# A change to a kernel

A Trainium2 kernel in raw Bass. Each change is traced through the code before it is run; then its result is given, and at the end why.

## The inputs

From the reference program:

~~~python
kernel_name = 'mk_adaln_ffn_d1_seqx_r4_5651e8'
_drawn_inputs = setup_inputs
def setup_inputs(seed: int=0):
    np.random.seed(seed)
    _w = jnp.asarray
    def _rec_inputs():
        import jax
        import jax.numpy as jnp
        _rk = jax.random.key(seed)
        x = 7.22e-05 + 1 * jax.random.normal(jax.random.fold_in(_rk, 1), (8, 512, 256), jnp.float32)
        _lenS = 512 - jax.random.randint(jax.random.fold_in(_rk, 7), (8,), 0, max(1, 512 // 4) + 1, jnp.int32)
        _lenS2 = 512 - jax.random.randint(jax.random.fold_in(_rk, 8), (8,), 0, max(1, 512 // 4) + 1, jnp.int32)
        cond_2048 = 0.997298 + 0.498944 * jax.random.normal(jax.random.fold_in(_rk, 11), (8, 512), jnp.float32)
        return (x, cond_2048)
    x, cond_2048 = _rec_inputs()
    def _L0_cond_setup():
        import jax, jax.numpy as jnp
        import numpy as np
        EPS_IN = 1e-05
        EPS_DM = 1e-08
        def _dcoef(weight, style):
            return jax.lax.rsqrt(jnp.einsum('oi,bi->bo', jnp.square(weight), jnp.square(style)) + EPS_DM)
        key = jax.random.key(seed)
        ks = jax.random.split(key, 7)
        B, S, H = (8, 256, 256)
        lim = 1.0 / np.sqrt(H)
        u = lambda k, shp: jax.random.uniform(k, shp, jnp.float32, -lim, lim)
        return {'x': jax.random.normal(ks[0], (B, S, H), jnp.float32), 'q_weight': u(ks[1], (H, H)), 'k_weight': u(ks[2], (H, H)), 'v_weight': u(ks[3], (H, H)), 'w_weight': u(ks[4], (H, H)), 'u_weight': u(ks[5], (H, H)), 'styles': jax.random.normal(ks[6], (B, 2 * H), jnp.float32) * 0.5 + 1.0, 'num_heads': 16}
    _L0_cond_all = _L0_cond_setup()
    _L0_cond_in = {k: v for k, v in _L0_cond_all.items() if k in ('q_weight', 'k_weight', 'v_weight', 'w_weight', 'u_weight')}
    del _L0_cond_all
    def _L0_ffn_setup():
        import jax, jax.numpy as jnp
        import numpy as np
        INT8_MAX = 127.0
        def _absmax_scale(x, axes):
            amax = jnp.max(jnp.abs(x), axis=axes, keepdims=True)
            return jnp.maximum(amax, 1e-12) / INT8_MAX
        key = jax.random.key(seed)
        k1, k2 = jax.random.split(key)
        lhs = jax.random.normal(k1, (4, 2048, 256), dtype=jnp.float32)
        rhs = jax.random.normal(k2, (256, 256), dtype=jnp.float32)
        return {'lhs': lhs, 'rhs': rhs}
    _L0_ffn_all = _L0_ffn_setup()
    _L0_ffn_in = {k: v for k, v in _L0_ffn_all.items() if k in ('rhs',)}
    del _L0_ffn_all
    return {'x': x, 'cond_2048': cond_2048, 'L0_cond_q_weight': _L0_cond_in['q_weight'], 'L0_cond_k_weight': _L0_cond_in['k_weight'], 'L0_cond_v_weight': _L0_cond_in['v_weight'], 'L0_cond_w_weight': _L0_cond_in['w_weight'], 'L0_cond_u_weight': _L0_cond_in['u_weight'], 'L0_ffn_rhs': _L0_ffn_in['rhs']}
def setup_inputs(seed=0):
    import zlib
    import numpy as np
    out = dict(_drawn_inputs(seed))
    spreads = {}
    factors = {}
    for name, (base, spread) in spreads.items():
        noise = np.random.default_rng([zlib.crc32(name.encode()), seed]).standard_normal(out[name].shape)
        drawn = base * np.exp(spread * noise) if base else spread * noise
        out[name] = jnp.asarray(drawn.astype(out[name].dtype))
    for name, factor in factors.items():
        out[name] = (out[name] * factor).astype(out[name].dtype)
    return out
~~~

## The kernel

This version passes the check below. Parts that the changes do not touch are left out, as marked.

~~~python
from contextlib import ExitStack
import concourse.bass as bass
from concourse import mybir
F32 = mybir.dt.float32
F32R = mybir.dt.float32r
BF16 = mybir.dt.bfloat16
I32 = mybir.dt.int32
ALU = mybir.AluOpType
ACT = mybir.ActivationFunctionType
AX = mybir.AxisListType
P = 128
INT8_MAX = 127.0
MAGIC = 1.5 * 2.0 ** 23
EPS_NORM, EPS_DEMOD, EPS_AMAX = 1e-5, 1e-8, 1e-12
SAFE_SCORE = 60.0
Q_PARTS = (0, 0, 1)
K_PARTS = (0, 1, 0)
PART_PRODUCTS = ((0, 0), (0, 1), (1, 0))
WQ, WK, WV, WW, WU = range(5)
class Tally:
    def __init__(self):
        self.count = 0
def step_fills(t, last):
    a, z, y = t + 1, t - 1, t - 2
    if t == 0:
        return [[("v", t, 1), ("v", t, 2)],
                [("v", t, 3), ("xt", a, 0), ("xt", a, 1)],
                [("q", a, 0), ("k", a, 0)],
                [("on", t, 0), ("rhs", 0, 0), ("q", a, 1)],
                [("k", a, 1)],
                [("on", t, 1), ("fold", a, 0), ("rhs", 0, 1)],
                [("norms", a, 0)],
                [("v", a, 0), ("on", t, 2), ("rhs", 0, 2)]]
    if t == last:
        return [[("v", t, 1), ("v", t, 2), ("on", z, 3)],
                [("v", t, 3), ("ot", z, 0), ("ot", z, 1)],
                [("ffn", y, 0), ("y", z, 0)],
                [("ffn", y, 1), ("on", t, 0), ("y", z, 1)],
                [("yqt", z, 0)],
                [("on", t, 1), ("yqt", z, 1)],
                [("ffn", z, 0)],
                [("on", t, 2), ("ffn", z, 1)]]
    ffn = [[("ffn", y, n)] if y >= 0 else [] for n in range(2)]
    return [[("v", t, 1), ("v", t, 2), ("on", z, 3)],
            [("v", t, 3), ("xt", a, 0), ("xt", a, 1)],
            [("ot", z, 0), ("q", a, 0), ("k", a, 0)],
            [("ot", z, 1), ("on", t, 0), ("q", a, 1)],
            ffn[0] + [("k", a, 1), ("y", z, 0)],
            ffn[1] + [("on", t, 1), ("fold", a, 0)],
            [("yqt", z, 0), ("y", z, 1), ("norms", a, 0)],
            [("v", a, 0), ("on", t, 2), ("yqt", z, 1)]]
def adaln_ffn_kernel(nc, x, cond, wq, wk, wv, ww, wu, rhs, out):
    B, S, H = x.shape
    NH, D = 16, H // 16
    KT = S // P
    HC = H // P
    G = NH // 4
    HG = P // D
    NB = len(Q_PARTS)
    BIAS = NB * D
    ROWS = BIAS + 2
    HALF = P // 2
    NP = NH // 2
    GP = NP // HC
    DV = 32
    ROUNDS = G * KT
    UNITS = 2 * ROUNDS
    SUPER = ROUNDS // 2
    RING = 3
    NW = 3
    M_USES = NH * KT + 1
    STACK = 2 * 2 * NB * 16
    SHIFT = 2 * 2 * 16
    ORDER = ([("cond", 0, 0)] + [("weight", 0, m) for m in range(5)] + [("sums", 0, 0)]
             + [("xt", 0, 0), ("xt", 0, 1), ("rows", 0, 0), ("rows", 0, 1)]
             + [("q", 0, 0), ("k", 0, 0), ("q", 0, 1), ("fold", 0, 0), ("k", 0, 1), ("norms", 0, 0), ("v", 0, 0)])
    PROLOGUE_USES = len(ORDER)
    USES_BY = []
    for t in range(B):
        for fill in step_fills(t, B - 1):
            ORDER += fill
        USES_BY.append(len(ORDER))
    ORDER += ([("on", B - 1, 3), ("ot", B - 1, 0), ("ot", B - 1, 1), ("y", B - 1, 0), ("y", B - 1, 1)]
              + [("yqt", B - 1, 0), ("yqt", B - 1, 1), ("ffn", B - 1, 0), ("ffn", B - 1, 1)])
    USE = {key: n for n, key in enumerate(ORDER)}
    assert len(USE) == len(ORDER)
    const_dram = nc.dram_tensor("const_dram", (2, 2, NP, S), F32).ap()
    rows_dram = nc.dram_tensor("rows_dram", (B, 3, H), F32).ap()
    ctx = ExitStack()
    with ctx:
        def sb(name, shape, dt=F32):
            return ctx.enter_context(nc.sbuf_tensor(name, shape, dt))
        def sem(name):
            return ctx.enter_context(nc.semaphore(name))
        ident = sb("ident", [P, P])
        ones = sb("ones", [P, P])
        head_ones = sb("head_ones", [P, 32], BF16)
        half = sb("half", [P, 1])
        wv_nat = sb("wv_nat", [P, HC, H])
        w_out_t = sb("w_out_t", [P, 2, HC, H])
        qk_w = sb("qk_w", [P, 2, 2, HC, H], F32R)
        vs_w = sb("vs_w", [P, 2, HC, 2 * H], F32R)
        rhs_q = sb("rhs_q", [P, HC, H], BF16)
        rhs_amax = sb("rhs_amax", [P, HC])
        rhs_scale = sb("rhs_scale", [P, HC])
        rhs_inv = sb("rhs_inv", [P, HC])
        rhs_scale_row = sb("rhs_scale_row", [P, H])
        cond_t = sb("cond_t", [P, 2 * HC, B])
        cond_sq = sb("cond_sq", [P, 2 * HC, B])
        demod = sb("demod", [P, 5 * HC, B])
        demod_sum = sb("demod_sum", [P, 5 * HC, B])
        demod_t = sb("demod_t", [P, 5 * HC, B])
        cols = sb("cols", [P, B, 4])
        x_sb = sb("x_sb", [P, KT, H])
        rows = sb("rows", [P, 4, H])
        stats = sb("stats", [P, KT, 6])
        mv = sb("mv", [P, KT, 2])
        var_eps = sb("var_eps", [P, KT])
        rstd = sb("rstd", [P, KT])
        x_t = sb("x_t", [P, 2, HC, S], F32R)
        parts = sb("parts", [P, 4, 2, S], F32R)
        squares = sb("squares", [P, 4, S], BF16)
        norm_max = sb("norm_max", [P, 1])
        norm_row = sb("norm_row", [1, P])
        norm_prod = sb("norm_prod", [1, 2, HG])
        bound = sb("bound", [1, 1])
        flag = sb("flag", [1, 1], I32)
        wv_scaled = sb("wv_scaled", [P, HC, H])
        w_demod = sb("w_demod", [P, 2, HC, H])
        skip = sb("skip", [P, 2, KT, H])
        v_aug = sb("v_aug", [P, KT, NH, DV])
        q_stack = sb("q_stack", [P, 2, NP, S], F32R)
        k_stack = sb("k_stack", [P, 2, NP, S], F32R)
        row_max = sb("row_max", [P, KT, NH])
        shift = sb("shift", [NH, 2, S], F32R)
        probs = sb("probs", [P, RING, 4, S])
        o_t = sb("o_t", [P, G, S])
        probs_flat = probs[:, :, :, :].rearrange("p r j t -> p (r j t)")
        w_sq = probs_flat[:, 0:5 * HC * H].rearrange("p (m c i) -> p m c i", m=5, c=HC)
        const_rows = probs_flat[0:2 * NP, 5 * HC * H:5 * HC * H + 2 * S].rearrange("h (j t) -> h j t", j=2)
        cond_nat = probs_flat[0:B, 5 * HC * H + 2 * S:5 * HC * H + 2 * S + 2 * H]
        qkv_t = o_t[:, :, :].rearrange("p g t -> p (g t)")[:, 0:3 * HC * H].rearrange(
            "p (m c o) -> p m c o", m=3, c=HC)
        w_t = [qkv_t[:, m, :, :] for m in range(3)] + [w_out_t[:, m, :, :] for m in range(2)]
        inv_den = sb("inv_den", [P, KT, 4])
        o_nat = sb("o_nat", [P, KT, H])
        o_t2 = sb("o_t2", [P, 2, HC, S // 2])
        y_q = o_t2[:, :, :, :].rearrange("p i c t -> p (i c t)").rearrange("p (k o) -> p k o", k=KT)
        x_res = sb("x_res", [P, KT, H])
        res = sb("res", [P, KT, H])
        amax = sb("amax", [P, KT])
        y_scale = sb("y_scale", [P, 2, KT])
        y_inv = sb("y_inv", [P, KT])
        demod_rows = o_nat[:, :, :].rearrange("p k h -> p (k h)")[0:B, 0:3 * H].rearrange(
# ... lines 155 to 163 left out
        scores = ctx.enter_context(nc.psum_tensor("scores", [P, 4, S], F32))
        o_acc = ctx.enter_context(nc.psum_tensor("o_acc", [P, S], F32))
        work = ctx.enter_context(nc.psum_tensor("work", [P, NW, S], F32))
# ... lines 167 to 196 left out
            def load_x(a):
                sp.dma_start(x_sb[:, :, :], x[a].rearrange("(k p) h -> p k h", p=P)).then_inc(x_loaded, 16)
                sp.dma_start(rows[:, 0, :], cond[a, 0:H].partition_broadcast(P)).then_inc(style_loaded, 16)
            def load_rows(a):
                sp.dma_start(rows[:, 1:4, :], rows_dram[a].partition_broadcast(P)).then_inc(rows_loaded, 16)
            def load_residual(z):
                sp.dma_start(x_res[:, :, :], x[z].rearrange("(k p) h -> p k h", p=P)).then_inc(res_loaded, 16)
            def wait(semaphore, value):
                sp.wait_ge(semaphore, value)
                sp.sem_inc(spare, 1)
            def zero_shift(par):
                for e in range(2):
                    sp.dma_start(q_stack[e * HALF + BIAS:e * HALF + ROWS, par, :, :].bitcast(F32), const_dram[0]
                                 ).then_inc(zero_loaded[par], 16)
# ... lines 211 to 284 left out
        def _(pool):
            nc.gpsimd.memset(ident[:, :], 0.0).then_inc(pool_setup, 1)
            pool.wait_ge(pool_setup, 1)
            nc.gpsimd.affine_select(out=ident[:, :], in_=ident[:, :], compare_op=ALU.not_equal, fill=1.0, base=0,
                                    pattern=[[-1, P]], channel_multiplier=1).then_inc(const_ready, 1)
            nc.gpsimd.memset(half[:, :], -0.5).then_inc(pool_setup, 1)
# ... lines 291 to 300 left out
            def inverse_root(a):
                pool.wait_ge(var_ready, a + 1)
                nc.gpsimd.tensor_tensor(rstd[:, :], var_eps[:, :], half[:, :].broadcast_to([P, KT]), ALU.pow
                                        ).then_inc(rstd_ready, 1)
# ... lines 305 to 329 left out
            def scale_values(a):
                for c in range(HC):
                    last = nc.gpsimd.tensor_scalar(wv_scaled[:, c, :], wv_nat[:, c, :], cols[:, a, 2 + c:3 + c],
                                                   None, ALU.mult)
                last.then_inc(wvs_ready, 1)
            def demodulate_output(b):
                pool.wait_ge(rows_loaded, b * 16 + 16)
                for c in range(HC):
                    last = nc.gpsimd.tensor_tensor(w_demod[:, b % 2, c, :], w_t[WW][:, c, :], rows[:, 2, :], ALU.mult)
                last.then_inc(wd_ready, 1)
            def square(a, n):
                pool.wait_ge(hi_ready, a * 4 + (n + 1))
                nc.gpsimd.tensor_tensor(squares[:, n, :], parts[:, n, 0, :], parts[:, n, 0, :], ALU.mult
                                        ).then_inc(squares_ready, 1)
            def add_residual(z):
                pool.wait_ge(res_loaded, z * 16 + 16)
                for i in range(2):
                    two = slice(2 * i, 2 * i + 2)
                    pool.wait_ge(res_ready, z * 2 + (i + 1))
                    nc.gpsimd.tensor_tensor(res[:, two, :], res[:, two, :], x_res[:, two, :], ALU.add
                                            ).then_inc(res_added, 1)
            def store(z):
                pool.wait_ge(res_added, z * 2 + 2)
                pool.sem_inc(spare, 1)
                nc.gpsimd.dma_start(out[z].rearrange("(k p) h -> p k h", p=P), res[:, :, :]).then_inc(pool_stored, 16)
# ... lines 355 to 381 left out
        def _(act):
# ... lines 383 to 391 left out
            def high_part(a, n):
                use = USE[("k" if n % 2 else "q", a, n // 2)]
                act.wait_ge(work_ready, use + 1)
                if a > 0:
                    act.wait_ge(stack_loaded[n // 2], a * STACK)
                elif n == 0:
                    act.wait_ge(cols_ready, 2)
                scale = cols[:, a, n // 2:n // 2 + 1] if n % 2 == 0 else 1.0
                nc.scalar.activation(parts[:, n, 0, :], work[:, use % NW, :], ACT.Copy, scale=scale
                                     ).then_inc(hi_ready, 1)
            def exponentials(r):
                for u in (2 * r, 2 * r + 1):
                    act.wait_ge(st_ready, u + 1)
                    if u % 2 == 0 and r >= RING:
                        act.wait_ge(pv_done, r - RING + 1)
                    pair = 2 * (u % 2)
                    nc.scalar.activation(probs[:, r % RING, pair:pair + 2, :], scores[:, pair:pair + 2, :],
                                         ACT.Exp).then_inc(exp_done, 1)
            def save_o(group):
                act.wait_ge(pv_done, KT * (group + 1))
                if group >= G:
                    act.wait_ge(work_ready, USE[("on", group // G - 1, group % G)] + 1)
                nc.scalar.activation(o_t[:, group % G, :], o_acc[:, :], ACT.Copy).then_inc(o_saved, 1)
            for n in range(4):
# ... lines 416 to 445 left out
        def _(dve):
            chain, taken = Tally(), Tally()
            def link(instruction):
                instruction.then_inc(dve_step, 1)
                chain.count += 1
                dve.wait_ge(dve_step, chain.count)
            def ready(*key):
                use = USE[key]
                assert use == taken.count, key
                taken.count += 1
                dve.wait_ge(work_ready, use + 1)
                return work[:, use % NW, :]
            def split(hi, lo, value):
                link(nc.vector.tensor_copy(hi, value))
                link(nc.vector.tensor_tensor(lo, value, hi, ALU.subtract))
            def modulate(a):
                dve.wait_ge(x_loaded, a * 16 + 16)
                dve.wait_ge(style_loaded, a * 16 + 16)
                link(nc.vector.tensor_tensor(x_sb[:, :, :], x_sb[:, :, :],
                                             rows[:, 0, :].unsqueeze(1).broadcast_to([P, KT, H]), ALU.mult))
            def measure():
                for k in range(KT):
                    last = nc.vector.bn_stats(stats[:, k, :], x_sb[:, k, :])
                link(last)
                dve.sem_inc(spare, 1)
                for k in range(KT):
                    last = nc.vector.bn_aggr(mv[:, k, :], stats[:, k, :])
                link(last)
                nc.vector.tensor_scalar(var_eps[:, :], mv[:, :, 1], EPS_NORM, None, ALU.add).then_inc(var_ready, 1)
            def normalise_x(a):
                dve.wait_ge(rstd_ready, a + 1)
                for k in range(KT):
                    last = nc.vector.tensor_scalar(x_sb[:, k, :], x_sb[:, k, :], mv[:, k, 0:1], rstd[:, k:k + 1],
                                                   ALU.subtract, ALU.mult)
                last.then_inc(xn_ready, 1)
            def features(a, c):
                split(x_t[:, 0, c, :], x_t[:, 1, c, :], ready("xt", a, c))
                dve.sem_inc(work_freed, 1)
                dve.sem_inc(xt_ready, 1)
# ... lines 485 to 499 left out
            def skip_matrix(a):
                bank = ready("fold", a, 0).rearrange("p (c o) -> p c o", c=HC)
                split(vs_w[:, 0, :, H:2 * H], vs_w[:, 1, :, H:2 * H], bank)
                dve.sem_inc(work_freed, 1)
                dve.sem_inc(fold_ready, 1)
            def v_and_skip(b, k):
                both = ready("v", b, k)
                if k == 0:
                    dve.wait_ge(rows_loaded, b * 16 + 16)
                nc.vector.tensor_tensor(v_aug[:, k, :, 0:D], both[:, 0:H].rearrange("p (h d) -> p h d", d=D),
                                        rows[:, 1, :].rearrange("p (h d) -> p h d", d=D), ALU.mult)
                nc.vector.tensor_tensor(skip[:, b % 2, k, :], both[:, H:2 * H], rows[:, 3, :], ALU.mult
                                        ).then_inc(v_ready, 1)
                dve.wait_ge(v_ready, b * KT + (k + 1))
                dve.sem_inc(work_freed, 1)
            def largest_norms(a):
                dve.wait_ge(norms_summed, a + 1)
                nc.vector.reduce_max(norm_max[:, :], work[:, USE[("norms", a, 0)] % NW, :], AX.X
                                     ).then_inc(norms_ready, 1)
            def bound_flag(a):
                link(nc.vector.tensor_copy(norm_row[:, :], ready("norms", a, 0)[0:1, 0:P]))
                dve.sem_inc(work_freed, 1)
                by_group = norm_row[:, :].rearrange("o (g w) -> o g w", g=HC)
                link(nc.vector.tensor_tensor(norm_prod[:, :, :], by_group[:, :, 0:HG], by_group[:, :, 32:32 + HG],
                                             ALU.mult))
                link(nc.vector.tensor_reduce(bound[:, :], norm_prod[:, :, :], AX.XY, ALU.max))
                if a > 0:
                    dve.wait_ge(m_ready, a * M_USES)
                    dve.wait_ge(shift_loaded, a * SHIFT)
                nc.vector.tensor_scalar(flag[:, :], bound[:, :], SAFE_SCORE * SAFE_SCORE, None, ALU.is_le
                                        ).then_inc(flag_ready, 1)
# ... lines 531 to 551 left out
            def normalise(z, g):
                o = ready("on", z, g).rearrange("p (q h e) -> p q h e", q=KT, e=DV)
                link(nc.vector.reciprocal(inv_den[:, :, :], o[:, :, :, D]))
                link(nc.vector.tensor_tensor(
                    o_nat[:, :, g * 4 * D:(g + 1) * 4 * D].rearrange("p q (h d) -> p q h d", d=D), o[:, :, :, 0:D],
                    inv_den[:, :, :].unsqueeze(3).broadcast_to([P, KT, 4, D]), ALU.mult))
                dve.sem_inc(on_ready, 1)
                dve.sem_inc(work_freed, 1)
            def output_features(z, i):
                link(nc.vector.tensor_copy(o_t2[:, i, :, :], ready("ot", z, i).rearrange("p (c t) -> p c t", c=HC)))
                dve.sem_inc(ot_ready, 1)
                dve.sem_inc(work_freed, 1)
            def quantise(z, i):
                two = slice(2 * i, 2 * i + 2)
                y, scale = y_q[:, two, :], y_scale[:, z % 2, two]
                link(nc.vector.tensor_tensor(y, ready("y", z, i).rearrange("p (k o) -> p k o", k=2),
                                             skip[:, z % 2, two, :], ALU.add))
                dve.sem_inc(work_freed, 1)
                link(nc.vector.tensor_reduce(amax[:, two], y, AX.X, ALU.max, apply_absolute_value=True))
                link(nc.vector.tensor_scalar(scale, amax[:, two], EPS_AMAX, 1.0 / INT8_MAX, ALU.max, ALU.mult))
                link(nc.vector.reciprocal(y_inv[:, two], scale))
                for k in range(2):
                    last = nc.vector.tensor_scalar(y_q[:, 2 * i + k, :], y[:, k, :], y_inv[:, 2 * i + k:2 * i + k + 1],
                                                   -INT8_MAX, ALU.mult, ALU.max)
                link(last)
                nc.vector.tensor_scalar(y_q[:, two, :], y_q[:, two, :], INT8_MAX, MAGIC, ALU.min, ALU.add
                                        ).then_inc(yq_ready, 1)
            def integers(z, i):
                link(nc.vector.tensor_scalar(y_qt[:, :, 2 * i * P:2 * (i + 1) * P],
                                             ready("yqt", z, i).rearrange("p (c t) -> p c t", c=HC), MAGIC, None,
                                             ALU.subtract))
                dve.sem_inc(yqt_ready, 1)
                dve.sem_inc(work_freed, 1)
            def product(z, i):
                if i == 0 and z > 0:
                    dve.wait_ge(pool_stored, z * 16 + 16)
                bank = ready("ffn", z, i)
                for k in range(2):
                    q = 2 * i + k
                    last = nc.vector.scalar_tensor_tensor(res[:, q, :], bank[:, k * H:(k + 1) * H],
                                                          y_scale[:, z % 2, q:q + 1], rhs_scale_row[:, :],
                                                          ALU.mult, ALU.mult)
                link(last)
                dve.sem_inc(work_freed, 1)
                dve.sem_inc(res_ready, 1)
            def right_features():
                link(nc.vector.tensor_copy(rhs_t[:, :, :], ready("rhs", 0, 0).rearrange("p (c k) -> p c k", c=HC)))
                dve.sem_inc(work_freed, 1)
                link(nc.vector.tensor_reduce(rhs_amax[:, :], rhs_t[:, :, :], AX.X, ALU.max, apply_absolute_value=True))
                link(nc.vector.tensor_scalar(rhs_scale[:, :], rhs_amax[:, :], EPS_AMAX, 1.0 / INT8_MAX,
                                             ALU.max, ALU.mult))
                link(nc.vector.reciprocal(rhs_inv[:, :], rhs_scale[:, :]))
                for c in range(HC):
                    link(nc.vector.tensor_scalar(rhs_t[:, c, :], rhs_t[:, c, :], rhs_inv[:, c:c + 1], -INT8_MAX,
                                                 ALU.mult, ALU.max))
                link(nc.vector.tensor_scalar(rhs_t[:, :, :], rhs_t[:, :, :], INT8_MAX, MAGIC, ALU.min, ALU.add))
                for c in range(HC):
                    last = nc.vector.tensor_scalar(rhs_diag[:, c, :], ident[:, :], rhs_scale[:, c:c + 1], None, ALU.mult)
                last.then_inc(rhs_ready, 1)
            def right_integers():
                nc.vector.tensor_scalar(rhs_q[:, :, :], ready("rhs", 0, 1).rearrange("p (c o) -> p c o", c=HC), MAGIC,
                                        None, ALU.subtract).then_inc(work_freed, 1)
            def right_scales():
                nc.vector.tensor_copy(rhs_scale_row[:, :], ready("rhs", 0, 2)[:, 0:H]).then_inc(work_freed, 1)
            link(nc.vector.memset(head_ones[:, :], 0.0))
            dve.wait_ge(const_ready, 2)
            with nc.allow_low_precision("sums of zeros and one 1"):
                link(nc.vector.tensor_reduce(head_ones[:, 0:HG].rearrange("p (e r) -> p e r", e=2),
                                             ident[:, :].rearrange("p (e d r) -> p e r d", e=2, d=D), AX.X, ALU.add))
            link(nc.vector.tensor_copy(cond_t[:, :, :], ready("cond", 0, 0)[:, 0:2 * HC * B].rearrange(
                "p (c b) -> p c b", b=B)))
            dve.sem_inc(work_freed, 1)
            link(nc.vector.tensor_tensor(cond_sq[:, :, :], cond_t[:, :, :], cond_t[:, :, :], ALU.mult))
            for m in range(5):
                dst = w_t[m].rearrange("p c o -> p (c o)")
                src = ready("weight", 0, m)
                if m in (WQ, WK):
                    dst = dst.rearrange("p (k e d r) -> p e k d r", e=2, d=D, r=GP)
                    src = src.rearrange("p (k r e d) -> p e k d r", e=2, d=D, r=GP)
                    nc.vector.tensor_copy(dst[:, 0], src[:, 0])
                    nc.vector.tensor_copy(dst[:, 1], src[:, 1]).then_inc(wt_ready, 1)
                else:
                    nc.vector.tensor_copy(dst, src).then_inc(wt_ready, 1)
                dve.wait_ge(wt_ready, m + 1)
                dve.sem_inc(work_freed, 1)
            modulate(0)
            measure()
            split(qk_w[:, 0, WQ, :, :], qk_w[:, 1, WQ, :, :], w_t[WQ])
            normalise_x(0)
            link(nc.vector.tensor_scalar(demod_sum[:, :, :],
                                         ready("sums", 0, 0)[:, 0:5 * HC * B].rearrange("p (c b) -> p c b", b=B),
                                         EPS_DEMOD, None, ALU.add))
            dve.sem_inc(work_freed, 1)
            dve.sem_inc(demod_summed, 1)
            dve.wait_ge(root_ready, 1)
            nc.vector.reciprocal(demod[:, :, :], demod[:, :, :]).then_inc(inverse_ready, 1)
            for c in range(HC):
                features(0, c)
            split(qk_w[:, 0, WK, :, :], qk_w[:, 1, WK, :, :], w_t[WK])
            dve.sem_inc(k_split, 1)
            link(nc.vector.tensor_copy(demod_rows[:, 0:2, :],
                                       ready("rows", 0, 0)[0:B, :].rearrange("b (m o) -> b m o", m=2)))
            dve.sem_inc(work_freed, 1)
            link(nc.vector.tensor_copy(demod_rows[:, 2, :], ready("rows", 0, 1)[0:B, 0:H]))
            dve.sem_inc(work_freed, 1)
            dve.sem_inc(demod_rows_ready, 1)
            split(vs_w[:, 0, :, 0:H], vs_w[:, 1, :, 0:H], w_t[WV])
            low_part(0, 0)
            low_part(0, 1)
            low_part(0, 2)
            skip_matrix(0)
            low_part(0, 3)
            largest_norms(0)
            bound_flag(0)
            v_and_skip(0, 0)
            row_shift(0)
            modulate(1)
            measure()
            normalise_x(1)
            for t in range(B):
                a, z, y = t + 1, t - 1, t - 2
                v_and_skip(t, 1)
                v_and_skip(t, 2)
                if z >= 0:
                    normalise(z, 3)
                v_and_skip(t, 3)
                if t == B - 1:
                    output_features(z, 0)
                    output_features(z, 1)
                    product(y, 0)
                    quantise(z, 0)
                    product(y, 1)
                    normalise(t, 0)
                    quantise(z, 1)
                    integers(z, 0)
                    normalise(t, 1)
                    integers(z, 1)
                    product(z, 0)
                    normalise(t, 2)
                    product(z, 1)
                    break
                features(a, 0)
                features(a, 1)
                if z >= 0:
                    output_features(z, 0)
                low_part(a, 0)
                low_part(a, 1)
                if z >= 0:
                    output_features(z, 1)
                normalise(t, 0)
                if t == 0:
                    right_features()
                low_part(a, 2)
                if a + 1 < B:
                    modulate(a + 1)
                if y >= 0:
                    product(y, 0)
                low_part(a, 3)
                if z >= 0:
                    quantise(z, 0)
                if y >= 0:
                    product(y, 1)
                normalise(t, 1)
                skip_matrix(a)
                if t == 0:
                    right_integers()
                if a + 1 < B:
                    measure()
                if z >= 0:
                    integers(z, 0)
                    quantise(z, 1)
                largest_norms(a)
                bound_flag(a)
                v_and_skip(a, 0)
                normalise(t, 2)
                if t == 0:
                    right_scales()
                if z >= 0:
                    integers(z, 1)
                row_shift(a)
                if a + 1 < B:
                    normalise_x(a + 1)
            normalise(B - 1, 3)
            for n in range(2):
                taken.count += 1
            for i in range(2):
                dve.wait_ge(ot_ready, 2 * (B - 1) + i + 1)
                dve.sem_inc(work_freed, 1)
            quantise(B - 1, 0)
            quantise(B - 1, 1)
            for i in range(2):
                taken.count += 1
                dve.wait_ge(yqt_ready, 2 * (B - 1) + i + 1)
                dve.sem_inc(work_freed, 1)
            product(B - 1, 0)
            product(B - 1, 1)
        @block.tensor
        def _(pe):
            def transpose(dst, src, rows=P):
                return nc.tensor.transpose(dst, src, ident[0:rows, 0:rows])
            def claim(*key):
                use = USE[key]
                if use >= NW:
                    pe.wait_ge(work_freed, use - NW + 1)
                return work[:, use % NW, :]
            def scores_of(r):
                t, g, kt = r // ROUNDS, r % ROUNDS // KT, r % KT
                if r % ROUNDS == 0:
                    pe.wait_ge(zero_loaded[t % 2], (t // 2 + 1) * 32)
                    pe.wait_ge(shift_loaded, t * SHIFT + SHIFT)
                    pe.wait_ge(ones_loaded, 64)
                if r % (ROUNDS // HC) == 0:
                    pe.wait_ge(stack_loaded[r % ROUNDS // (ROUNDS // HC)], t * STACK + STACK)
                for u in (2 * r, 2 * r + 1):
                    if u >= 2:
                        pe.wait_ge(exp_done, u - 1)
                    for e in range(2):
                        top = e * HALF
                        last = nc.tensor.matmul(scores[:, 2 * (u % 2) + e, :],
                                                k_stack[top:top + ROWS, t % 2, 2 * g + u % 2, kt * P:(kt + 1) * P],
                                                q_stack[top:top + ROWS, t % 2, 2 * g + u % 2, :], start=True, stop=True)
                    last.then_inc(st_ready, 1)
            def values_of(r):
                t, g, kt = r // ROUNDS, r % ROUNDS // KT, r % KT
                if g == 0:
                    pe.wait_ge(v_ready, t * KT + kt + 1)
                if kt == 0 and r > 0:
                    pe.wait_ge(o_saved, r // KT)
                pe.wait_ge(exp_done, 2 * r + 2)
                for j in range(4):
                    last = nc.tensor.matmul(o_acc[DV * j:DV * (j + 1), :], v_aug[:, kt, 4 * g + j, :],
                                            probs[:, r % RING, j, :], start=(kt == 0), stop=(kt == KT - 1))
                last.then_inc(pv_done, 1)
            def x_transposed(a, c):
                if c == 0:
                    pe.wait_ge(xn_ready, a + 1)
                bank = claim("xt", a, c)
                for k in range(KT):
                    last = transpose(bank[:, k * P:(k + 1) * P], x_sb[:, k, c * P:(c + 1) * P])
                last.then_inc(work_ready, 1)
            def projected(kind, a, g):
                if kind == "q" and g == 0:
                    pe.wait_ge(xt_ready, a * 2 + 2)
                if kind == "k" and a == 0 and g == 0:
                    pe.wait_ge(k_split, 1)
                bank = claim(kind, a, g)
                m = WQ if kind == "q" else WK
                operands = [(qk_w[:, i, m, c, g * P:(g + 1) * P], x_t[:, j, c, :])
                            for c in range(HC) for i, j in PART_PRODUCTS]
                for n, (lhs, right) in enumerate(operands):
                    last = nc.tensor.matmul(bank, lhs, right, start=(n == 0), stop=(n == len(operands) - 1))
                last.then_inc(work_ready, 1)
            def skip_matrix(a):
                pe.wait_ge(wvs_ready, a + 1)
                bank = claim("fold", a, 0)
                for hc in range(HC):
                    for c in range(HC):
                        last = nc.tensor.matmul(bank[:, hc * H:(hc + 1) * H], wv_scaled[:, c, hc * P:(hc + 1) * P],
                                                w_t[WU][:, c, :], start=(c == 0), stop=(c == HC - 1))
                last.then_inc(work_ready, 1)
            def values(b, k):
                if k == 0:
                    pe.wait_ge(fold_ready, b + 1)
                bank = claim("v", b, k)
                operands = [(x_t[:, i, c, k * P:(k + 1) * P], vs_w[:, j, c, :])
                            for c in range(HC) for i, j in PART_PRODUCTS]
                for n, (lhs, right) in enumerate(operands):
                    last = nc.tensor.matmul(bank, lhs, right, start=(n == 0), stop=(n == len(operands) - 1))
                last.then_inc(work_ready, 1)
            def norms(a):
                pe.wait_ge(squares_ready, a * 4 + 4)
                bank = claim("norms", a, 0)
                for n in range(4):
                    last = nc.tensor.matmul(bank[32 * n:32 * (n + 1), :], head_ones[:, :], squares[:, n, :],
                                            start=True, stop=True)
                last.then_inc(norms_summed, 1)
            def norms_transposed(a):
                pe.wait_ge(norms_ready, a + 1)
                bank = work[:, USE[("norms", a, 0)] % NW, :]
                transpose(bank[0:1, 0:P], norm_max[:, :]).then_inc(work_ready, 1)
            def row_maxima(a, uses_done):
                pe.wait_ge(flag_ready, a + 1)
                pe.sem_inc(spare, 1)
                small = pe.value_load(flag[0:1, 0:1], min_val=0, max_val=1)
                with pe.If(small == 1):
                    pe.sem_inc(m_ready, M_USES)
                with pe.Else():
                    pe.wait_ge(work_freed, uses_done)
                    for g in range(HC):
                        pe.wait_ge(stack_loaded[g], a * STACK + STACK)
                    for k in range(KT):
                        for h in range(NH):
                            n = k * NH + h
                            if n >= NW:
                                pe.wait_ge(m_freed, a * M_USES + (n - NW + 1))
                            rows_of = slice(h // NP * HALF, h // NP * HALF + BIAS)
                            nc.tensor.matmul(work[:, n % NW, :], q_stack[rows_of, a % 2, h % NP, k * P:(k + 1) * P],
                                             k_stack[rows_of, a % 2, h % NP, :], start=True, stop=True
                                             ).then_inc(m_ready, 1)
                    pe.wait_ge(m_freed, a * M_USES + (M_USES - 1))
                    for k in range(KT):
                        last = transpose(work[0:NH, 0, k * P:(k + 1) * P], row_max[:, k, :])
                    last.then_inc(m_ready, 1)
                    pe.wait_ge(m_freed, a * M_USES + M_USES)
                pe.nop()
            def to_natural(z, g):
                pe.wait_ge(o_saved, z * G + g + 1)
                bank = claim("on", z, g)
                for q in range(KT):
                    last = transpose(bank[:, q * P:(q + 1) * P], o_t[:, g, q * P:(q + 1) * P])
                last.then_inc(work_ready, 1)
            def transpose_pair(bank, src, i):
                for c in range(HC):
                    for k in range(2):
                        last = transpose(bank[:, (2 * c + k) * P:(2 * c + k + 1) * P],
                                         src[:, 2 * i + k, c * P:(c + 1) * P])
                last.then_inc(work_ready, 1)
            def to_features(z, i):
                pe.wait_ge(on_ready, z * G + G)
                transpose_pair(claim("ot", z, i), o_nat, i)
            def output(z, i):
                pe.wait_ge(ot_ready, z * 2 + (i + 1))
                if i == 0:
                    pe.wait_ge(wd_ready, z + 1)
                bank = claim("y", z, i)
                for k in range(2):
                    for c in range(HC):
                        last = nc.tensor.matmul(bank[:, k * H:(k + 1) * H], o_t2[:, i, c, k * P:(k + 1) * P],
                                                w_demod[:, z % 2, c, :], start=(c == 0), stop=(c == HC - 1))
                last.then_inc(work_ready, 1)
            def quantised_transposed(z, i):
                pe.wait_ge(yq_ready, z * 2 + (i + 1))
                transpose_pair(claim("yqt", z, i), y_q, i)
            def int_product(z, i):
                pe.wait_ge(yqt_ready, z * 2 + (i + 1))
                bank = claim("ffn", z, i)
                for k in range(2):
                    tok = slice((2 * i + k) * P, (2 * i + k + 1) * P)
                    for c in range(HC):
                        last = nc.tensor.matmul(bank[:, k * H:(k + 1) * H], y_qt[:, c, tok], rhs_q[:, c, :],
                                                start=(c == 0), stop=(c == HC - 1))
                last.then_inc(work_ready, 1)
            def right_features():
                pe.wait_ge(rhs_loaded, 16)
                bank = claim("rhs", 0, 0)
                for kc in range(HC):
                    for c in range(HC):
                        last = transpose(bank[:, c * H + kc * P:c * H + (kc + 1) * P],
                                         rhs_nat[:, kc, c * P:(c + 1) * P])
                last.then_inc(work_ready, 1)
            def right_integers():
                pe.wait_ge(rhs_ready, 1)
                bank = claim("rhs", 0, 1)
                for c in range(HC):
                    for kc in range(HC):
                        last = transpose(bank[:, kc * H + c * P:kc * H + (c + 1) * P],
                                         rhs_t[:, c, kc * P:(kc + 1) * P])
                last.then_inc(work_ready, 1)
            def right_scales():
                bank = claim("rhs", 0, 2)
                for c in range(HC):
                    last = nc.tensor.matmul(bank[:, c * P:(c + 1) * P], ones[:, :], rhs_diag[:, c, :],
                                            start=True, stop=True)
                last.then_inc(work_ready, 1)
            def fill(t, i):
                a, z, y = t + 1, t - 1, t - 2
                first, last = t == 0, t == B - 1
                if i == 0:
                    values(t, 1)
                    values(t, 2)
                    if not first:
                        to_natural(z, 3)
                elif i == 1:
                    values(t, 3)
                    if last:
                        to_features(z, 0)
                        to_features(z, 1)
                    else:
                        x_transposed(a, 0)
                        x_transposed(a, 1)
                elif i == 2:
                    if last:
                        int_product(y, 0)
                        output(z, 0)
                    else:
                        if not first:
                            to_features(z, 0)
                        projected("q", a, 0)
                        projected("k", a, 0)
                elif i == 3:
                    if last:
                        int_product(y, 1)
                        to_natural(t, 0)
                        output(z, 1)
                    else:
                        if not first:
                            to_features(z, 1)
                        to_natural(t, 0)
                        if first:
                            right_features()
                        projected("q", a, 1)
                elif i == 4:
                    if last:
                        quantised_transposed(z, 0)
                    else:
                        if y >= 0:
                            int_product(y, 0)
                        projected("k", a, 1)
                        if not first:
                            output(z, 0)
                elif i == 5:
                    if y >= 0 and not last:
                        int_product(y, 1)
                    to_natural(t, 1)
                    if last:
                        quantised_transposed(z, 1)
                    else:
                        skip_matrix(a)
                        if first:
                            right_integers()
                elif i == 6:
                    if last:
                        int_product(z, 0)
                    else:
                        if not first:
                            quantised_transposed(z, 0)
                            output(z, 1)
                        norms(a)
                else:
                    if last:
                        to_natural(t, 2)
                        int_product(z, 1)
                    else:
                        norms_transposed(a)
                        values(a, 0)
                        to_natural(t, 2)
                        if first:
                            right_scales()
                        else:
                            quantised_transposed(z, 1)
                        row_maxima(a, USES_BY[t])
            pe.wait_ge(const_ready, 2)
            pe.wait_ge(cond_loaded, 16)
            bank = claim("cond", 0, 0)
            for c in range(2 * HC):
                last = transpose(bank[:, c * B:(c + 1) * B], cond_nat[:, c * P:(c + 1) * P], rows=B)
            last.then_inc(work_ready, 1)
            for m in range(5):
                pe.wait_ge(w_loaded[m], 16)
                bank = claim("weight", 0, m)
                for oc in range(HC):
                    for c in range(HC):
                        last = transpose(bank[:, c * H + oc * P:c * H + (oc + 1) * P],
                                         w_nat[m][:, oc, c * P:(c + 1) * P])
                last.then_inc(work_ready, 1)
            bank = claim("sums", 0, 0)
            for m in range(5):
                pe.wait_ge(w_sq_ready, m + 1)
                style = 0 if m <= WV else HC
                for g in range(HC):
                    for c in range(HC):
                        last = nc.tensor.matmul(bank[:, (m * HC + g) * B:(m * HC + g + 1) * B],
                                                w_sq[:, m, c, g * P:(g + 1) * P], cond_sq[:, style + c, :],
                                                start=(c == 0), stop=(c == HC - 1))
            last.then_inc(work_ready, 1)
            x_transposed(0, 0)
            x_transposed(0, 1)
            pe.wait_ge(demod_ready, 1)
            for n, ms in enumerate(((WV, WW), (WU,))):
                bank = claim("rows", 0, n)
                for i, m in enumerate(ms):
                    for g in range(HC):
                        last = transpose(bank[0:B, i * H + g * P:i * H + (g + 1) * P], demod[:, m * HC + g, :])
                last.then_inc(work_ready, 1)
            for _ in range(4):
                nc.tensor.matmul(scores[:, 0, 0:P], ones[:, :], ident[:, :], start=True, stop=True)
            projected("q", 0, 0)
            projected("k", 0, 0)
            projected("q", 0, 1)
            skip_matrix(0)
            projected("k", 0, 1)
            norms(0)
            norms_transposed(0)
            values(0, 0)
            row_maxima(0, PROLOGUE_USES)
            for t in range(B):
                for i in range(SUPER):
                    r = t * ROUNDS + 2 * i
                    scores_of(r)
                    if r > 0:
                        values_of(r - 2)
                        values_of(r - 1)
                    scores_of(r + 1)
                    fill(t, i)
            values_of(B * ROUNDS - 2)
            values_of(B * ROUNDS - 1)
            z = B - 1
            to_natural(z, 3)
            to_features(z, 0)
            to_features(z, 1)
            output(z, 0)
            output(z, 1)
            quantised_transposed(z, 0)
            quantised_transposed(z, 1)
            int_product(z, 0)
            int_product(z, 1)
_INS = ['x', 'cond_2048', 'L0_cond_q_weight', 'L0_cond_k_weight', 'L0_cond_v_weight', 'L0_cond_w_weight',
        'L0_cond_u_weight', 'L0_ffn_rhs']
def kernel(**inputs):
    import numpy as _np
    import concourse.bacc as _bacc
    from concourse import mybir as _mybir
    from concourse.bass_utils import run_bass_kernel_spmd as _run
    nc = _bacc.Bacc("TRN2", target_bir_lowering=False, num_devices=1)
    arrays, args = {}, []
    for name in _INS:
        a = _np.ascontiguousarray(inputs[name])
        arrays[f"in_{name}_dram"] = a
        args.append(nc.dram_tensor(f"in_{name}_dram", a.shape, _mybir.dt.from_np(a.dtype), kind="ExternalInput").ap())
    shape = inputs['x'].shape
    o = nc.dram_tensor("out_0_dram", shape, _mybir.dt.float32, kind="ExternalOutput").ap()
    adaln_ffn_kernel(nc, *args, o)
    r = _run(nc, [arrays], core_ids=[0])
    return r.results[0]["out_0_dram"]
~~~

## The check

Each version is built for the chip and then run in the instruction-level simulator with its race detector on. The run must end, and the outputs must be finite and agree with the reference within bounds. A version can fail by a data race, a semaphore race, a deadlock, NaN or inf, wrong values, a read of memory that it has not written, or a refusal by the build. The simulator fills memory that was never written with NaN and refuses most reads of bytes that still belong to an earlier tile.

## Change 1, to the kernel above

~~~diff
--- before.py
+++ after.py
@@ -913,16 +913,18 @@
                     last = nc.tensor.matmul(bank[:, c * P:(c + 1) * P], ones[:, :], rhs_diag[:, c, :],
                                             start=True, stop=True)
                 last.then_inc(work_ready, 1)
-            def fill(t, i):
+            def fill(t, i, second_round):
                 a, z, y = t + 1, t - 1, t - 2
                 first, last = t == 0, t == B - 1
                 if i == 0:
                     values(t, 1)
+                    second_round()
                     values(t, 2)
                     if not first:
                         to_natural(z, 3)
                 elif i == 1:
                     values(t, 3)
+                    second_round()
                     if last:
                         to_features(z, 0)
                         to_features(z, 1)
@@ -932,16 +934,19 @@
                 elif i == 2:
                     if last:
                         int_product(y, 0)
+                        second_round()
                         output(z, 0)
                     else:
                         if not first:
                             to_features(z, 0)
                         projected("q", a, 0)
+                        second_round()
                         projected("k", a, 0)
                 elif i == 3:
                     if last:
                         int_product(y, 1)
                         to_natural(t, 0)
+                        second_round()
                         output(z, 1)
                     else:
                         if not first:
@@ -949,20 +954,24 @@
                         to_natural(t, 0)
                         if first:
                             right_features()
+                        second_round()
                         projected("q", a, 1)
                 elif i == 4:
                     if last:
                         quantised_transposed(z, 0)
+                        second_round()
                     else:
                         if y >= 0:
                             int_product(y, 0)
                         projected("k", a, 1)
+                        second_round()
                         if not first:
                             output(z, 0)
                 elif i == 5:
                     if y >= 0 and not last:
                         int_product(y, 1)
                     to_natural(t, 1)
+                    second_round()
                     if last:
                         quantised_transposed(z, 1)
                     else:
@@ -972,18 +981,22 @@
                 elif i == 6:
                     if last:
                         int_product(z, 0)
+                        second_round()
                     else:
                         if not first:
                             quantised_transposed(z, 0)
                             output(z, 1)
+                        second_round()
                         norms(a)
                 else:
                     if last:
                         to_natural(t, 2)
+                        second_round()
                         int_product(z, 1)
                     else:
                         norms_transposed(a)
                         values(a, 0)
+                        second_round()
                         to_natural(t, 2)
                         if first:
                             right_scales()
@@ -1040,9 +1053,11 @@
                     scores_of(r)
                     if r > 0:
                         values_of(r - 2)
-                        values_of(r - 1)
-                    scores_of(r + 1)
-                    fill(t, i)
+                    def second_round():
+                        scores_of(r + 1)
+                        if r > 0:
+                            values_of(r - 1)
+                    fill(t, i, second_round)
             values_of(B * ROUNDS - 2)
             values_of(B * ROUNDS - 1)
             z = B - 1
~~~

### Trace

1. Hunks in order.
- `def fill(t, i, second_round)`: new parameter, plus one call in i=0 (after `values(t, 1)`) and one in i=1 (after `values(t, 3)`).
- i=2: a call in each branch, before `output(z, 0)` or before `projected("k", a, 0)`.
- i=3: a call in each branch, after `to_natural(t, 0)` (and `right_features` at t=0).
- i=4: a call after `quantised_transposed(z, 0)`, or after `projected("k", a, 1)`. i=5: after `to_natural(t, 1)`.
- i=6 and i=7: calls in each branch.
- Main loop: `scores_of(r + 1)` and `values_of(r - 1)` move into `second_round`, scores first. Touched: `scores`, `o_acc`, `v_aug`, `probs`, `q_stack`, `k_stack`, and the semaphores `st_ready`, `pv_done`, `exp_done`, `o_saved`, `v_ready`. No shape, bank or allocation changes.

2. Is every round issued exactly once? Tracing i=0..7 for first, middle and last t gives exactly one call on each path. The closure takes `r` from the loop, but it is called inside the same iteration. At r=0 it issues scores 1 only. At r=2: scores 2, values 0, scores 3, values 1. At the last r=126 (B=8, ROUNDS=16): scores 126, values 124, scores 127, values 125, then 126 and 127 after the loop. Both streams keep ascending order, so `pv_done` = n still means rounds 0..n-1 and `st_ready` keeps its unit numbering.

3. Does the use order of `work` change? Inside `fill` the claims keep their order, and neither `scores_of` nor `values_of` claims `work`. The DVE assertion `assert use == taken.count, key` and the bank `use % NW` are unaffected.

4. Can the `scores`/`probs` ring now deadlock? `scores_of(r+1)` waits for `exp_done` up to 2r+2, which is exponentials(r). That needs `pv_done` >= r-2, so values through r-3. For r=6 this is values 3, issued in the second round of r=4. exponentials(7) needs `pv_done` >= 5, so values 4, issued just before fill 3. values 5 needs `exp_done` 12, units 0..11, from rounds already scored. The ring closes without a cycle.

5. `o_acc`: `values_of` with kt=0 waits `o_saved >= r // KT`. Such a round is a multiple of 4, so it is always the r-2 call. For values 4 at r=6, `o_saved` 1 needs `pv_done` 4, which comes from values 3, in the second round of r=4. The producer is earlier on PE, and ACT's copy is awaited before the bank is restarted.

6. `v_aug` is single-buffered, and DVE's overwrite has no wait on `pv_done`. What orders the write of slice k for t after the last read for t-1? `v_and_skip` takes `ready("v", b, k)`, set by the last matmul of `values(b, k)`. The Trainium skill's TensorE page states that matmuls start and complete in program order, so earlier `values_of` matmuls are finished by then.
- Slice 0: `values(a, 0)` at i=7, r=16t+14, is before `second_round`. The last reader is round 16t+12, the r-2 call, already issued.
- Slice 1: `values(t, 1)` at r=16t is before `second_round`; the last reader is 16t-3, issued in the preceding super-round.
- Slice 2: the last reader is 16t-2, the r-2 call. It precedes `values(t, 2)`.
- Slice 3: the last reader is 16t-1, now in `second_round` of i=0. `values(t, 3)` is in i=1, later.
The tightest is slice 0, with round 13 (slice 1) still outstanding but not overwritten. No race here.

7. Is new `v_aug` data ready for `values_of`? Rounds 16t+1 and 16t+3 come in the second rounds of i=1 and i=2; `v_ready` waits t*4+2 and t*4+4. `values(t, 1)` through `values(t, 3)` were issued in i=0 and i=1, and DVE's intervening `normalise(z, 3)` needs on(z,3), issued in i=0. Satisfiable.

8. `to_natural` waits on `o_saved`. on(t,0) at i=3, r=6: group 0 ends with round 3, and values through 4 are issued. on(t,1) at i=5, r=10: group 1 ends at 7, values through 8 are issued. on(t,2) at i=7 needs 11. on(z,3) at i=0 needs 16t-1, which `second_round` issues before it; a call placed after `to_natural(z, 3)` would have hung, and this one is not.

9. Claims that now precede `scores_of(r+1)`: can DVE's freeing depend on those scores? `work` is three deep.
- i=2: q0 claims the bank of xt0, freed by `features(a, 0)`, with no ACT exponent of round 5 in the path.
- i=3: on0 claims q0's bank, freed by `low_part(a, 0)`; its body is left out, but it consumes the product of `high_part(a, 0)`.
- i=4: k1 claims on0's bank for t>=2, behind `low_part(a, 1)`.
- i=5: on1 claims k1's bank for t>=2, behind `low_part(a, 3)`. k1 is issued before scores 9, on1 before scores 11.
These are satisfiable if ACT reaches `high_part` for q0 without needing scores 7, and for k1 without needing scores 11. ACT's sequence is left out and is not guessed. In the printed code nothing in `high_part` waits on those scores; only its unseen position could.

10. One more ACT position matters: `save_o` for a group ending at r-1. If it stood before exponentials(r), scores r+1 would wait for it while values r-1 stands behind them. After exponentials(r) it is harmless: scores r+1 need only exponentials(r), then values r-1 is issued and `save_o` proceeds. No printed line puts it first.

11. `q_stack`/`k_stack` parity: the last scores of t-1, round 16t-1, are in `second_round` of i=7, before `row_maxima`. Loads for t+1 write that parity; they carry projections q(a,·) and k(a,·), which PE issues from i=2 of t. The reads are therefore finished. The shift rows' loader is left out. The stack waits in `scores_of` belong to even rounds (r % 8 == 0), not moved ones.

12. i=6 and i=7: yqt0 and y1 claim banks freed by `product(y, 1)` and `normalise(t, 1)`; values(a,0) claims yqt0's bank, freed by `integers(z, 0)`, which DVE runs before `largest_norms(a)`. `norms_transposed` waits `norms_ready` from work already issued in i=6. At t=7, yqt(z,1) follows the second round, and its `yq_ready` comes from y(z,1) in i=3. None needs the odd round.

13. Weighing. Buffer orders hold by PE program order and existing waits; streams and counts are unchanged. The riskiest new access is the write of `v_aug[:, 0]` while values 16t+13 is still to come; it is closed by `values_of(r - 2)` standing ahead of `fill` and by `ready("v", b, k)`. The remaining doubt is a hang through ACT's unseen order. The forecast is a pass.

Verdict before the run: it passes the check (chance of passing: 76 in 100).

### Result

The version passed the check. It also gave the right result on a Trainium2 chip.

## Why change 1 passed

A near version deadlocked:

~~~text
DeadlockException: Deadlock detected!
simulate(): machine quiescent with 13 timeline(s) still parked — deadlock:
  Core 0: PE waits for ACT, ACT waits for PE.
  The program has branches, so an instruction said to be still to come may never run.
  Core 0: PE is stuck at I-5307 (EventSemaphore, just before kernel.py:751): o_saved (Sem158) is 3 and must be >= 4. ACT I-1071 (Activation, kernel.py:414) would add 1, but ACT is stuck at it; 28 more instructions would add to it.
[cut]
~~~

From that version to this one:

~~~diff
--- before.py
+++ after.py
@@ -33,5 +33,5 @@
                 [("v", a, 0), ("on", t, 2), ("rhs", 0, 2)]]
     if t == last:
-        return [[("v", t, 1), ("on", z, 3), ("v", t, 2)],
+        return [[("v", t, 1), ("v", t, 2), ("on", z, 3)],
                 [("v", t, 3), ("ot", z, 0), ("ot", z, 1)],
                 [("ffn", y, 0), ("y", z, 0)],
@@ -42,5 +42,5 @@
                 [("on", t, 2), ("ffn", z, 1)]]
     ffn = [[("ffn", y, n)] if y >= 0 else [] for n in range(2)]
-    return [[("v", t, 1), ("on", z, 3), ("v", t, 2)],
+    return [[("v", t, 1), ("v", t, 2), ("on", z, 3)],
             [("v", t, 3), ("xt", a, 0), ("xt", a, 1)],
             [("ot", z, 0), ("q", a, 0), ("k", a, 0)],
@@ -672,7 +672,7 @@
                 a, z, y = t + 1, t - 1, t - 2
                 v_and_skip(t, 1)
+                v_and_skip(t, 2)
                 if z >= 0:
                     normalise(z, 3)
-                v_and_skip(t, 2)
                 v_and_skip(t, 3)
                 if t == B - 1:
@@ -919,8 +919,8 @@
                 if i == 0:
                     values(t, 1)
+                    second_round()
+                    values(t, 2)
                     if not first:
                         to_natural(z, 3)
-                    second_round()
-                    values(t, 2)
                 elif i == 1:
                     values(t, 3)
~~~

The delicate place is `fill` at i=0. The change moves `values_of(r - 1)` into `second_round`, and `to_natural(z, 3)` begins with `pe.wait_ge(o_saved, z * G + g + 1)`. That save covers the group whose last round is 16t-1, and at r=16t this round is exactly r-1. So `second_round()` must be issued before `to_natural(z, 3)`. The passing version puts it straight after `values(t, 1)`.

The near version had `to_natural(z, 3)` first. At t=1, z=0 the wait is 0*4+3+1 = 4, and the message reads `o_saved` "is 3 and must be >= 4". ACT I-1071 is likely the `save_o` activation. It needs `pv_done` at `KT * (group + 1)` = 16, while values 0 to 14 give only 15. Round 15 stands behind PE's own wait, so PE and ACT wait on each other.

The other hunks only keep `step_fills` and the DVE order in line with PE's new order of claims. The deciding rule comes from the code: PE issues in order, and a wait blocks everything behind it. The message confirms it.

`v_aug` stays ordered, since `ready("v", b, k)` follows matmuls that, by the Trainium skill's TensorE page, complete in program order.

The trace in hindsight. The forecast was right. Step 8 decided it: it saw that on(z,3) needs round 16t-1, and that a call after `to_natural(z, 3)` "would have hung", which the near run shows.

Step 9, "q0 claims the bank of xt0" and "on0 claims q0's bank", is false at t=0: the order v1, v2, v3, xt0, xt1, q0, k0, on0 gives q0 the bank of v3 and on0 that of xt1. At t=7, where there is no q0 or k1, on0 takes the bank of ffn(y,0), and "on1 claims k1's bank for t>=2" fails too: on1 takes on0's bank, freed by `normalise(t, 0)`.

Step 12, "yqt0 and y1 claim banks freed by product(y, 1)", is false at t=1, where no ffn precedes: yqt0 takes y0's bank, freed by `quantise(z, 0)`. Its "values(a,0) claims yqt0's bank" is false at t=0, where there is no yqt0: it takes the bank of fold, freed by DVE's `skip_matrix(a)`.

None of these alters the verdict. Steps 9 and 10 rested on ACT's left-out order, and step 11 on a left-out loader; the pass settles the hang doubts of 9 and 10.

To carry over. When a producer round is moved into a callback placed among other work on the same in-order queue, check every semaphore wait ahead of the callback: none may need, even through another engine, the round inside it.
